# Split-precision convolution products widened from one context chunk to two, with the pair products shared between GpSimd and ScalarE and the probability-transpose buffer moved into the arena

A Trainium2 kernel in raw Bass, reviewed for correctness before it was run.

## The reference

~~~python
import numpy as np
import jax
import jax.numpy as jnp
def _softmax(x, axis=-1):
    return jax.nn.softmax(x, axis=axis)
def _gelu(x):
    return jax.nn.gelu(x, approximate=True)
def _silu(x):
    return jax.nn.silu(x)
def _sigmoid(x):
    return jax.nn.sigmoid(x)
def _layernorm(x, axis=-1, eps=1e-05):
    m = jnp.mean(x, axis=axis, keepdims=True)
    v = jnp.var(x, axis=axis, keepdims=True)
    return (x - m) / jnp.sqrt(v + eps)
def _scatter_add(tgt, idx, src, axis=0):
    return tgt.at[idx].add(src)
def _segment_sum(src, seg, n):
    return jax.ops.segment_sum(src, seg, n)
kernel_name = 'mk_decoder_preln_d1_seqx_r4_aa304b'
def setup_inputs(seed: int=0):
    np.random.seed(seed)
    _w = jnp.asarray
    def _rec_inputs():
        import jax
        import jax.numpy as jnp
        _rk = jax.random.key(seed)
        x = 0.0003765 + 1 * jax.random.normal(jax.random.fold_in(_rk, 1), (16, 256, 512), jnp.float32)
        _lenS = 256 - jax.random.randint(jax.random.fold_in(_rk, 7), (16,), 0, max(1, 256 // 4) + 1, jnp.int32)
        _lenS2 = 256 - jax.random.randint(jax.random.fold_in(_rk, 8), (16,), 0, max(1, 256 // 4) + 1, jnp.int32)
        _ctx_2048P = jax.random.normal(jax.random.fold_in(_rk, 11), (16, 16, 512), jnp.float32)
        _ctx_2048c = jax.random.dirichlet(jax.random.fold_in(_rk, 511), 0.3 * jnp.ones((16,), jnp.float32), (16, 256))
        _ctx_2048t = jnp.einsum('bsk,bkd->bsd', _ctx_2048c, _ctx_2048P)
        _ctx_2048t = _ctx_2048t * jax.lax.rsqrt(jnp.mean(jnp.square(_ctx_2048t)) + 1e-12) * 0.953939
        ctx_2048 = -0.000292821 + 1.00034 * (_ctx_2048t + 0.3 * jax.random.normal(jax.random.fold_in(_rk, 611), (16, 256, 512), jnp.float32))
        return (x, ctx_2048)
    x, ctx_2048 = _rec_inputs()
    def _L0_attn_setup():
        import jax, jax.numpy as jnp
        import numpy as np
        import math
        B, T = (4, 256)
        D_MODEL = 512
        HEAD_DIM = 64
        N_HEADS = 32
        N_KV = 8
        Q_MULT = N_HEADS // N_KV
        SLIDING_WINDOW = 128
        CAUSAL = True
        SM_SCALE = 1.0 / math.sqrt(HEAD_DIM)
        ROPE_THETA = 150000.0
        SCALING = 32.0
        NTK_ALPHA = 1.0
        NTK_BETA = 32.0
        ICL = 256
        def _rope_cos_sin(t_len):
            d_half = HEAD_DIM // 2
            freq = ROPE_THETA ** (np.arange(0, HEAD_DIM, 2, dtype=np.float32) / HEAD_DIM)
            concentration = 0.1 * math.log(SCALING) + 1.0
            low = d_half * math.log(ICL / (NTK_BETA * 2 * math.pi)) / math.log(ROPE_THETA)
            high = d_half * math.log(ICL / (NTK_ALPHA * 2 * math.pi)) / math.log(ROPE_THETA)
            interpolation = 1.0 / (SCALING * freq)
            extrapolation = 1.0 / freq
            ramp = np.clip((np.arange(d_half, dtype=np.float32) - low) / (high - low), 0.0, 1.0)
            mask = 1.0 - ramp
            inv_freq = interpolation * (1.0 - mask) + extrapolation * mask
            freqs = np.outer(np.arange(t_len, dtype=np.float32), inv_freq)
            return (jnp.asarray(np.cos(freqs) * concentration, jnp.float32), jnp.asarray(np.sin(freqs) * concentration, jnp.float32))
        def _apply_rope(x, cos, sin):
            x1, x2 = jnp.split(x, 2, axis=-1)
            return jnp.concatenate([x1 * cos - x2 * sin, x2 * cos + x1 * sin], axis=-1)
        key = jax.random.key(seed)
        ks = jax.random.split(key, 6)
        qkv_dim = HEAD_DIM * (N_HEADS + 2 * N_KV)
        return {'x': jax.random.normal(ks[0], (B, T, D_MODEL), jnp.float32), 'qkv_w': jax.random.normal(ks[1], (qkv_dim, D_MODEL), jnp.float32) * 0.02, 'qkv_b': jax.random.normal(ks[2], (qkv_dim,), jnp.float32) * 0.02, 'out_w': jax.random.normal(ks[3], (D_MODEL, N_HEADS * HEAD_DIM), jnp.float32) * 0.02, 'out_b': jax.random.normal(ks[4], (D_MODEL,), jnp.float32) * 0.02, 'sinks': jax.random.normal(ks[5], (N_HEADS,), jnp.float32) * (1.0 / math.sqrt(HEAD_DIM))}
    _L0_attn_all = _L0_attn_setup()
    _L0_attn_in = {k: v for k, v in _L0_attn_all.items() if k in ('qkv_w', 'qkv_b', 'out_w', 'out_b', 'sinks')}
    del _L0_attn_all
    def _L0_xattn_setup():
        import jax, jax.numpy as jnp
        import numpy as np
        key = jax.random.key(seed)
        k1, k2, k3, k4, k5 = jax.random.split(key, 5)
        B, D_MODEL, L = (2, 256, 512)
        HEAD_DIM = 8
        H = D_MODEL // HEAD_DIM
        return {'k': jax.random.normal(k1, (B, D_MODEL, L), dtype=jnp.float32), 'v': jax.random.normal(k2, (B, D_MODEL, L), dtype=jnp.float32), 'q': jax.random.normal(k3, (B, D_MODEL, L), dtype=jnp.float32), 'ssm_kernel': jax.random.normal(k4, (H, L), dtype=jnp.float32), 'D': jax.random.normal(k5, (H,), dtype=jnp.float32), 'head_dim': HEAD_DIM}
    _L0_xattn_all = _L0_xattn_setup()
    _L0_xattn_in = {k: v for k, v in _L0_xattn_all.items() if k in ('ssm_kernel', 'D')}
    del _L0_xattn_all
    def _L0_ffn_setup():
        import math
        import jax, jax.numpy as jnp
        import numpy as np
        DIM = 512
        RANK = 8
        B, T = (4, 1024)
        def _orthogonal(key, n):
            a = jax.random.normal(key, (n, n), dtype=jnp.float32)
            q, r = jnp.linalg.qr(a)
            q = q * jnp.sign(jnp.diagonal(r))[None, :]
            return q
        key = jax.random.key(seed)
        kx, kf = jax.random.split(key)
        x = jax.random.normal(kx, (B, T, DIM), dtype=jnp.float32)
        fkeys = jax.random.split(kf, RANK)
        factors = jnp.stack([_orthogonal(fkeys[r], DIM) * (r + 1) ** (-0.5) for r in range(RANK)])
        bias = jnp.zeros((DIM,), dtype=jnp.float32)
        return {'x': x, 'factors': factors, 'bias': bias}
    _L0_ffn_all = _L0_ffn_setup()
    _L0_ffn_in = {k: v for k, v in _L0_ffn_all.items() if k in ('factors', 'bias')}
    del _L0_ffn_all
    return {'x': x, 'ctx_2048': ctx_2048, 'L0_attn_qkv_w': _L0_attn_in['qkv_w'], 'L0_attn_qkv_b': _L0_attn_in['qkv_b'], 'L0_attn_out_w': _L0_attn_in['out_w'], 'L0_attn_out_b': _L0_attn_in['out_b'], 'L0_attn_sinks': _L0_attn_in['sinks'], 'L0_xattn_ssm_kernel': _L0_xattn_in['ssm_kernel'], 'L0_xattn_D': _L0_xattn_in['D'], 'L0_ffn_factors': _L0_ffn_in['factors'], 'L0_ffn_bias': _L0_ffn_in['bias']}
def reference(x, ctx_2048, L0_attn_qkv_w, L0_attn_qkv_b, L0_attn_out_w, L0_attn_out_b, L0_attn_sinks, L0_xattn_ssm_kernel, L0_xattn_D, L0_ffn_factors, L0_ffn_bias):
    import jax
    import jax.numpy as jnp
    def _L0_attn_ref(x, qkv_w, qkv_b, out_w, out_b, sinks):
        import jax, jax.numpy as jnp
        import numpy as np
        import math
        B, T = (4, 256)
        D_MODEL = 512
        HEAD_DIM = 64
        N_HEADS = 32
        N_KV = 8
        Q_MULT = N_HEADS // N_KV
        SLIDING_WINDOW = 128
        CAUSAL = True
        SM_SCALE = 1.0 / math.sqrt(HEAD_DIM)
        ROPE_THETA = 150000.0
        SCALING = 32.0
        NTK_ALPHA = 1.0
        NTK_BETA = 32.0
        ICL = 256
        def _rope_cos_sin(t_len):
            d_half = HEAD_DIM // 2
            freq = ROPE_THETA ** (np.arange(0, HEAD_DIM, 2, dtype=np.float32) / HEAD_DIM)
            concentration = 0.1 * math.log(SCALING) + 1.0
            low = d_half * math.log(ICL / (NTK_BETA * 2 * math.pi)) / math.log(ROPE_THETA)
            high = d_half * math.log(ICL / (NTK_ALPHA * 2 * math.pi)) / math.log(ROPE_THETA)
            interpolation = 1.0 / (SCALING * freq)
            extrapolation = 1.0 / freq
            ramp = np.clip((np.arange(d_half, dtype=np.float32) - low) / (high - low), 0.0, 1.0)
            mask = 1.0 - ramp
            inv_freq = interpolation * (1.0 - mask) + extrapolation * mask
            freqs = np.outer(np.arange(t_len, dtype=np.float32), inv_freq)
            return (jnp.asarray(np.cos(freqs) * concentration, jnp.float32), jnp.asarray(np.sin(freqs) * concentration, jnp.float32))
        def _apply_rope(x, cos, sin):
            x1, x2 = jnp.split(x, 2, axis=-1)
            return jnp.concatenate([x1 * cos - x2 * sin, x2 * cos + x1 * sin], axis=-1)
        Bv, Tv, _ = x.shape
        qkv = x @ qkv_w.T + qkv_b
        q = qkv[..., :N_HEADS * HEAD_DIM].reshape(Bv, Tv, N_KV, Q_MULT, HEAD_DIM)
        k = qkv[..., N_HEADS * HEAD_DIM:(N_HEADS + N_KV) * HEAD_DIM].reshape(Bv, Tv, N_KV, HEAD_DIM)
        v = qkv[..., (N_HEADS + N_KV) * HEAD_DIM:].reshape(Bv, Tv, N_KV, HEAD_DIM)
        cos, sin = _rope_cos_sin(Tv)
        q = _apply_rope(q, cos[:, None, None, :], sin[:, None, None, :])
        k = _apply_rope(k, cos[:, None, :], sin[:, None, :])
        logits = jnp.einsum('bqhmd,bkhd->bhmqk', q, k) * SM_SCALE
        i = jnp.arange(Tv)[:, None]
        j = jnp.arange(Tv)[None, :]
        mask = jnp.zeros((Tv, Tv), dtype=bool)
        if CAUSAL:
            mask = mask | (j > i)
        if SLIDING_WINDOW > 0:
            mask = mask | (j <= i - SLIDING_WINDOW)
        logits = jnp.where(mask, -jnp.inf, logits)
        m = jnp.max(logits, axis=-1, keepdims=True)
        e = jnp.exp(logits - m)
        s = sinks.reshape(N_KV, Q_MULT)[None, :, :, None, None]
        exp_sink = jnp.exp(s - m)
        w = e / (jnp.sum(e, axis=-1, keepdims=True) + exp_sink)
        out = jnp.einsum('bhmqk,bkhd->bqhmd', w, v).reshape(Bv, Tv, N_HEADS * HEAD_DIM)
        return out @ out_w.T + out_b
    def _L0_xattn_ref(k, v, q, ssm_kernel, D, head_dim):
        import jax, jax.numpy as jnp
        import numpy as np
        B, HD, L = k.shape
        H = HD // head_dim
        fft_size = 2 * L
        k_ = k.reshape(B, H, head_dim, L)
        v_ = v.reshape(B, H, head_dim, L)
        q_ = q.reshape(B, H, head_dim, L)
        kv = jnp.einsum('bhil,bhjl->bijhl', k_, v_)
        kv_f = jnp.fft.rfft(kv, n=fft_size)
        kernel_f = jnp.fft.rfft(ssm_kernel, n=fft_size)
        y = jnp.fft.irfft(kv_f * kernel_f, n=fft_size)[..., :L]
        out = y + kv * D[None, None, None, :, None]
        out = jnp.einsum('bijhl,bhil->bjhl', out, q_)
        out = jnp.transpose(out, (0, 2, 1, 3)).reshape(B, H * head_dim, L)
        return out.astype(k.dtype)
    def _L0_ffn_ref(x, factors, bias):
        import math
        import jax, jax.numpy as jnp
        import numpy as np
        DIM = 512
        RANK = 8
        B, T = (4, 1024)
        def _orthogonal(key, n):
            a = jax.random.normal(key, (n, n), dtype=jnp.float32)
            q, r = jnp.linalg.qr(a)
            q = q * jnp.sign(jnp.diagonal(r))[None, :]
            return q
        rank = factors.shape[0]
        mixed = jnp.einsum('btd,rde->bte', x, factors)
        mixed = mixed / math.sqrt(rank) + bias
        return mixed
    x = x + _L0_attn_ref(_layernorm(x, axis=-1), L0_attn_qkv_w, L0_attn_qkv_b, L0_attn_out_w, L0_attn_out_b, L0_attn_sinks)
    x = x + _L0_xattn_ref(ctx_2048, ctx_2048, _layernorm(x, axis=-1), L0_xattn_ssm_kernel, L0_xattn_D, 8)
    x = x + _L0_ffn_ref(_layernorm(x, axis=-1), L0_ffn_factors, L0_ffn_bias)
    return x
_drawn_inputs = setup_inputs
def setup_inputs(seed=0):
    import zlib
    import numpy as np
    out = dict(_drawn_inputs(seed))
    spreads = {'L0_ffn_bias': (0.0, 2.0)}
    factors = {'L0_attn_sinks': 42.323, 'L0_ffn_factors': 5.397}
    for name, (base, spread) in spreads.items():
        noise = np.random.default_rng([zlib.crc32(name.encode()), seed]).standard_normal(out[name].shape)
        drawn = base * np.exp(spread * noise) if base else spread * noise
        out[name] = jnp.asarray(drawn.astype(out[name].dtype))
    for name, factor in factors.items():
        out[name] = (out[name] * factor).astype(out[name].dtype)
    return out
~~~

## The kernel before

This version passed the check below.

Parts that the change does not touch are left out, as marked.

~~~python
import math
from collections import namedtuple
from contextlib import ExitStack
import numpy as np
import concourse.bass as bass
from concourse import mybir
F32 = mybir.dt.float32
I32 = mybir.dt.int32
F32R = mybir.dt.float32r
ALU = mybir.AluOpType
ACT = mybir.ActivationFunctionType
AX = mybir.AxisListType
P = 128
B, T, D = 16, 256, 512
NT = T // P
KD = D // P
HD = 64
NKV, QM = 8, 4
NH = NKV * QM
GS = NKV // 2
NU = QM + 2
NO = GS * QM // 2
SM_SCALE = 1.0 / math.sqrt(HD)
MASKED = 1.0e30
EPS = 1e-5
SK = P + T
CH, CD = 32, 8
RANK = 8
NPAIR = CD * (CD + 1) // 2
BG = 8
ALONE = 6
NBG = B // BG
NY = BG * NPAIR
PADW = P + D
TW = CH * PADW // P
Programs = namedtuple("Programs", "sync tensor scalar gpsimd vector")
def rope_tables():
    theta, scaling, alpha, beta, icl = 150000.0, 32.0, 1.0, 32.0, 256
    half = HD // 2
    freq = theta ** (np.arange(0, HD, 2, dtype=np.float32) / HD)
    conc = 0.1 * math.log(scaling) + 1.0
    low = half * math.log(icl / (beta * 2 * math.pi)) / math.log(theta)
    high = half * math.log(icl / (alpha * 2 * math.pi)) / math.log(theta)
    ramp = np.clip((np.arange(half, dtype=np.float32) - low) / (high - low), 0.0, 1.0)
    mask = 1.0 - ramp
    inv = 1.0 / (scaling * freq) * (1.0 - mask) + 1.0 / freq * mask
    ang = np.outer(np.arange(T, dtype=np.float32), inv)
    cos = (np.cos(ang) * conc).astype(np.float32)
    sin = (np.sin(ang) * conc).astype(np.float32)
    cos, sin = np.tile(cos.T, (GS, 1)), np.tile(sin.T, (GS, 1))
    key = np.stack([cos, -sin, sin], axis=1)
    return np.ascontiguousarray(np.stack([-SM_SCALE * key, key]).astype(np.float32))
def score_masks():
    q, k = np.arange(P)[:, None], np.arange(P)[None, :]
    later = np.where(k > q, MASKED, 0.0)
    return np.concatenate([later, np.zeros((P, P)), q > k, q <= k], axis=1).astype(np.float32)
def wait_apart(eng, passed, *waits):
    for s, v in waits:
        if not isinstance(v, int) or v > 0:
            eng.wait_ge(s, v)
    eng.sem_inc(passed, 1)
class Space:
    def __init__(self, nc, ctx):
        self.nc = nc
        self.big = 0
        self.moving = self.big + B * KD * T
        self.outer = self.moving + 8 * KD * T
        self.tables = self.outer + 3 * NO * D
        self.fsum = self.tables + 6 * T + 2 * GS * HD
        self.probs = self.fsum + KD * D
        self.pairs = self.probs + 8 * T
        words = self.pairs + 4 * NY
        ctx.enter_context(nc.sbuf_tensor("arena", [P, words], F32))
        self.base = nc.sbuf_base - 4 * words
        self.id_sb = ctx.enter_context(nc.sbuf_tensor("id_sb", [P, P], F32))
        self.queries = self.at("queries", self.big, B, KD, T)
        self.factors = self.at("factors", self.fsum, KD, D)
        self.banks = ctx.enter_context(nc.psum_tensor("banks", [P, 2 * KD, 512], F32))
    def at(self, name, first, *dims, dt=F32):
        return self.nc.alloc_sbuf_tensor_at(name, [P, *dims], dt, offset=self.base + 4 * first)
def attention_part(nc, ctx, space, conv, mix, x, wqkv, bqk, bv, wout, bout, sinks, rope, masks, ident, factors, ssm_pad,
                   dcoef, x1_dram, q2_dram, pad_dram, x1_stored, x1t_stored, qk_done, v_done, m_ready, sin_ready, v_ready,
                   qr_ready, masked, pt_masked, ot_lo, out_done, x1_ready, x1t_evac, f_in, tap_out, one_added):
    part_dram = nc.dram_tensor("x_part_rows", [B, T, D], F32).ap()
    xt_dram = nc.dram_tensor("xt_split", [B, 2, P, KD * T], F32).ap()
    def sb(name, shape, dt=F32):
        return ctx.enter_context(nc.sbuf_tensor(name, shape, dt))
    def sem(name):
        return ctx.enter_context(nc.semaphore(name))
    wh = space.at("wh", space.big, NU, KD, T, dt=F32R)
    wl = space.at("wl", space.big + NU * KD * T, NU, KD, T, dt=F32R)
    wol = space.at("wol", space.big + 2 * NU * KD * T, NO, D, dt=F32R)
    woh = space.at("woh", space.outer, NO, D, dt=F32R)
    oTh = space.at("oTh", space.outer + NO * D, 2, NO, T, dt=F32R)
    oTl = space.at("oTl", space.outer + 2 * NO * D, 2, NO, T, dt=F32R)
    xTh = space.at("xTh", space.moving, 2, KD, T, dt=F32R)
    xTl = space.at("xTl", space.moving + 2 * KD * T, 2, KD, T, dt=F32R)
    m1 = space.at("m1", space.moving + 4 * KD * T, 2, 2, T)
    m2 = space.at("m2", space.moving + 5 * KD * T, 2, 2, T)
    qT = space.at("qT", space.moving + 6 * KD * T, 2, 2, T)
    kT = space.at("kT", space.moving + 7 * KD * T, 2, 2, T)
    rope_sb = space.at("rope_sb", space.tables, 2, 3, T)
    bv_sb = space.at("bv_sb", space.tables + 6 * T, 2, GS * HD)
    fsum, id_sb = space.factors, space.id_sb
    bqk_sb = sb("bqk_sb", [P, 2, QM + 1, 2])
    bo_sb = sb("bo_sb", [P, D])
    sink_sb = sb("sink_sb", [P, NH])
    mask_sb = sb("mask_sb", [P, 4 * P])
    x_in = sb("x_in", [P, NT, D])
    xn = sb("xn", [P, NT, D])
    stats = sb("stats", [P, NT, 6])
    mv = sb("mv", [P, NT, 2])
    veps = sb("veps", [P, NT])
    rstd = sb("rstd", [P, NT])
    mhalf = sb("mhalf", [P, NT])
    vv = sb("vv", [P, 2, NT, GS * HD])
    pr = space.at("pr", space.probs, 4, 2, T)
    mx = sb("mx", [P, 4, 2 * NT])
    sk = sb("sk", [P, 4, 2 * NT])
    es = sb("es", [P, 4, 2 * NT])
    ac = sb("ac", [P, 4, 2 * NT])
    den = sb("den", [P, 4, 2 * NT])
    rden = sb("rden", [P, 4, 2 * NT])
    pT = sb("pT", [P, 2, 2, SK])
    xb = sb("xb", [P, NT, D])
    x1 = sb("x1", [P, NT, D])
    x1n = xn
    x1T = x_in[:].rearrange("p t d -> p (t d)").rearrange("p (c n) -> p c n", c=KD)
    st2 = sb("st2", [P, NT, 6])
    mv2 = sb("mv2", [P, NT, 2])
    ve2 = sb("ve2", [P, NT])
    rs2 = sb("rs2", [P, NT])
    taps = sb("taps", [P, TW])
    tap_h = sb("tap_h", [P, TW], F32R)
    tap_l = sb("tap_l", [P, TW], F32R)
    through = sb("through", [P, 1])
    sP = space.banks[:, 0:GS]
    wP, pP, vP, oP = [space.banks[:, GS + i] for i in range(4)]
    def flat(a):
        return a.rearrange("p a n -> p (a n)")
    first_raw = [flat(x1[:]), flat(xb[:]), pr[:, 0:2].rearrange("p s a n -> p (s a n)"),
                 pr[:, 2:4].rearrange("p s a n -> p (s a n)")]
    second_raw = [flat(x_in[:]), flat(xn[:])]
    c_in = sem("c_in")
    id_in = sem("id_in")
    rope_in = sem("rope_in")
    mask_landed = sem("mask_landed")
    passed = sem("passed")
    raw_in = [sem(f"raw_in{i}") for i in range(4)]
    raw2_in = [sem(f"raw2_in{i}") for i in range(2)]
    hi_done = sem("hi_done")
# ... lines 152 to 186 left out
    NCONST = 4
    NM, HM = 2 * B // 2, B // 2
    NS = NU + NO // 2
# ... lines 190 to 193 left out
    class Body:
        def __init__(self, m, sweep, number=None):
            self.m, self.sweep, self.number = m, sweep, number
            self.first = number == 0
            self.drain = number == NM
            self.joint = number == HM
        def here(self, p, lag):
            n = p - lag
            return not (self.first and n < 0) and not (self.drain and n >= 0)
        def window(self, p):
            return 2 * self.m + p // 4
# ... lines 205 to 207 left out
    def fresh(y, p):
        return y.sweep == 0 and not (y.number == HM - 1 and p >= 4)
    def x_after(y, p):
        return y.sweep == 0 and y.number != HM - 1
    def x_next(y, p, j):
        return p % 4 in (1, 2) and j == 0 and fresh(y, p)
    def late(y, lag, p):
        if y.number is None:
            return y.sweep == 1
        return 2 * y.number + p // 4 - lag >= B
    X1_AT = {2: 0, 4: 1}
    X1_LAST = {2: 0, 3: 1}
    def x1_here(y, p, j):
        tiles = X1_LAST if y.drain and p >= 4 else X1_AT
        return tiles.get(2 * (p % 4) + j) if late(y, 3, p) else None
    UNIT_AT = {0: 0, 1: 1, 3: 2, 5: 3, 6: 4, 7: 5}
    V_UNIT = 4
    def unit_of(p, j):
        return UNIT_AT.get(2 * (p % 4) + j)
    def unit_bank(y, p, n):
        return oP if y.first and p < 4 and n not in (0, V_UNIT) else wP
    def rope_index(n):
        return n if n < V_UNIT else n - 1
    RESIDUAL_AT = {3: 0, 7: 1}
    PARTS_AT = {1: [1], 2: [2, 3], 3: [4], 4: [5, 6], 5: [7], 7: [0]}
    def residual_tile(y, p, j):
        return None if y.first else RESIDUAL_AT.get(2 * (p % 4) + j)
    def parts_of(y, p, j):
        sl = 2 * (p % 4) + j
        if y.first and p < 7 or y.drain and p == 7 and j == 1:
            return []
        return PARTS_AT.get(sl, [])
    def split_now(y, p, j):
        k = 2 * p + j
        if y.first and k < NS - 2:
            return [(2 + k, 2 + k)]
        if y.number == HM - 1 and k in (9, 10, 12, 14, 15):
# ... lines 245 to 252 left out
    def split_last(y, p, j):
        k = 2 * p + j - 1
        if y.first or y.number == 1 and k < 0:
            return []
        if k < 0:
# ... lines 258 to 272 left out
    def sync(sp):
# ... lines 274 to 374 left out
        sp.dma_start(q2_dram[B - 1], x1T).then_inc(x1t_stored, 16)
    def tensor(pe):
        pe.wait_ge(id_in, 16)
        def x_transposes(v, t, bank=wP):
# ... lines 379 to 531 left out
    def scalar(act):
        def split_high(i, n):
            src, landed, count = raw_of(i)
            act.wait_ge(landed, count)
            if i >= NS and n < NU:
                if n == V_UNIT:
# ... lines 538 to 540 left out
            elif i >= NS:
                act.wait_ge(out_done, 8 * (B - 1) + 4 + n - NU + 1)
            act.copy(placed(n, wh, woh), src).then_inc(hi_done, 1)
        def x_high(v, s, t, saves, bank=wP):
            act.wait_ge(xt_done, 2 * v + t + 1)
            wait(act, qk_done, (QM + 1) * (v - 1))
            wait(act, v_done, v - 1)
            wait(act, xt_saved[s], 32 * saves)
            act.copy(xTh[:, s, :, t * P:(t + 1) * P], bank[:].rearrange("p (c n) -> p c n", c=KD)).then_inc(xt_hi, 1)
        def bent(y, p, i, bank):
            v = y.window(p)
# ... lines 552 to 571 left out
        def p_evac(y, p, j):
            h = 16 * y.m + 2 * (p - 3) + j
            act.wait_ge(pt_done, h + 1)
            wait(act, pv_done, h - 1)
            act.copy(pT[:, j, :, 0:P], pP[:].rearrange("p (a k) -> p a k", a=2)[:, :, 0:P]).then_inc(pt_evac, 1)
        def o_high(y, u, j):
            h = 16 * y.m + 2 * u + j
            c = 2 * (u % 4) + j
            act.wait_ge(pv_done, h + 1)
            wait(act, out_done, 8 * (y.window(u) - 2) + 4 + c // 2 + 1)
            act.copy(oTh[:, (u // 4) % 2, c], vP[:, 0:T]).then_inc(ot_hi, 1)
        def x1_evac(r, t, bank=wP):
            n = 2 * (r - B) + t
            act.wait_ge(x1t_done, n + 1)
            wait(act, x1t_stored, 16 * (r - B))
            act.copy(x1T[:, :, t * P:(t + 1) * P], bank[:].rearrange("p (c n) -> p c n", c=KD)).then_inc(x1t_evac, 1)
        act.dma_start(id_sb[:], ident).then_inc(id_in, 16)
        split_high(0, 0)
# ... lines 590 to 593 left out
        def body(y):
            for p in range(8):
# ... lines 596 to 616 left out
                if y.number == 1 and p == 0:
                    act.wait_ge(tap_added, 1)
                    act.copy(tap_h[:], taps[:]).then_inc(tap_hi, 1)
                if y.drain and p in (4, 6):
                    conv.first_queries(act, p // 2 - 2)
# ... lines 622 to 626 left out
    def gpsimd(pool):
# ... lines 628 to 632 left out
        def rotate(y, p, i):
# ... lines 634 to 637 left out
            if y.first and p == 0 and i == 0:
                pool.wait_ge(rope_in, 48)
            pool.tensor_tensor(m2[:, s], m2[:, s], rope_sb[:, 1 if i == 0 else 0, 1:3], ALU.mult).then_inc(sin_ready, 1)
            pool.wait_ge(sin_ready, (QM + 1) * v + i + 1)
            pool.wait_ge(m_ready, (QM + 1) * v + i + 1)
# ... lines 643 to 649 left out
        def sinks_shifted(y, p, j):
# ... lines 651 to 655 left out
            pool.tensor_tensor(sk[:, s, :].rearrange("p (a t) -> p a t", a=2), mx[:, s, :].rearrange("p (a t) -> p a t", a=2),
                               sink_sb[:, head:head + 2].unsqueeze(2).broadcast_to([P, 2, NT]), ALU.add).then_inc(sk_ready, 1)
        power(veps, rstd, ve_ready, rstd_ready, 1)
        def split_low(i, n):
# ... lines 660 to 703 left out
    def vector(dve):
        def layernorm_stats(src, st, t, chain):
            dve.bn_stats(st[:, t, :], src[:, t, :]).then_inc(chain, 1)
        def layernorm_spread(st, mvv, ve, chain, n, ready):
# ... lines 708 to 711 left out
            dve.wait_ge(chain, 3 * n + 3)
            dve.tensor_scalar(ve[:], mvv[:, :, 1], EPS, None, ALU.add).then_inc(ready, 1)
        def layernorm_end(dst, src, mvv, rs, done, t):
            dve.tensor_scalar(dst[:, t, :], src[:, t, :], mvv[:, t, 0:1], rs[:, t:t + 1],
                              ALU.subtract, ALU.mult).then_inc(done, 1)
        def ln1_stats(v, t):
            if t == 0:
# ... lines 719 to 744 left out
        def v_evac(y, p):
# ... lines 746 to 748 left out
            dve.tensor_tensor(vv[:, p // 4], wP[:].rearrange("p (t n) -> p t n", t=NT),
                              bv_sb[:, y.sweep].unsqueeze(1).broadcast_to([P, NT, GS * HD]), ALU.add).then_inc(v_ready, 1)
        def mask_min(y, p, j):
            h = 16 * y.m + 2 * (p - 2) + j
            s = (2 * p + j) % 4
            pair = slice(2 * j, 2 * j + 2)
            wait_apart(dve, passed, (mask_landed, 16), (s_done, 8 * y.m + p - 1), (pt_done, h - 3), (es_ready, h - 3))
            dve.copy_predicated(sP[:, pair, 2 * P:3 * P], mask_sb[:, 0:P].bitcast(I32).unsqueeze(1).broadcast_to([P, 2, P]),
                                sP[:, pair, P:2 * P]).then_inc(merged, 1)
            for t in range(NT):
# ... lines 759 to 765 left out
        def divide(y, u, j):
# ... lines 767 to 773 left out
            quarters = pr[:, s].rearrange("p a (t k) -> p (a t) k", t=NT)
            dve.tensor_tensor(quarters, quarters, rden[:, s].unsqueeze(2).broadcast_to([P, 2 * NT, P]), ALU.mult).then_inc(pn_ready, 1)
        def mask_transposed(y, p, j):
            h = 16 * y.m + 2 * (p - 3) + j
            dve.wait_ge(pt_evac, h + 1)
            wait(dve, pv_done, h - 1)
            src = pP[:].rearrange("p (a k) -> p a k", a=2)[:, :, P:2 * P]
            dve.tensor_tensor(pT[:, j, :, P:SK].rearrange("p a (u q) -> p a u q", u=2),
                              src.unsqueeze(2).broadcast_to([P, 2, 2, P]),
                              mask_sb[:, 2 * P:4 * P].rearrange("p (u q) -> p u q", u=2).unsqueeze(1).broadcast_to([P, 2, 2, P]),
                              ALU.mult).then_inc(pt_masked, 1)
        def o_low(y, u, j):
            h = 16 * y.m + 2 * u + j
# ... lines 787 to 819 left out
        def body(y):
            for p in range(8):
                for j in range(2):
                    for i, n in split_last(y, p, j):
                        split_low(i, n)
                    if y.drain and p == 5 and j == 1:
                        conv.first_sums(dve)
                    if residual_tile(y, p, j) is not None:
                        residual(y, p, residual_tile(y, p, j))
                    u, jj = (p - 3, 1) if j == 0 else (p - 2, 0)
# ... lines 830 to 833 left out
                    n = unit_of(p, j)
                    early = 2 * (p % 4) + j in (1, 3) and not fresh(y, p) and not y.drain
                    if early:
                        mask_min(y, p, j)
                    if n is not None and not y.drain:
                        if y.first and n == V_UNIT and p < 4:
                            dve.wait_ge(c_in, 16 * NCONST)
                        if n == V_UNIT:
# ... lines 842 to 844 left out
                    if x_next(y, p, j):
                        x_low(y.window(p) + 1, (p // 4 + 1) % 2, p % 4 - 1)
                    if y.here(p, 2) and not early:
                        mask_min(y, p, j)
                    u, jj = (p - 4, 1) if j == 0 else (p - 3, 0)
# ... lines 850 to 852 left out
                    if sl in (4, 6) and x_after(y, p):
                        ln1_stats(y.window(p) + 2, (sl - 4) // 2)
                    if y.first and p == 0:
                        for t in range(NT):
                            if j == 0:
                                ln1_stats(1, t)
                            else:
                                ln1_end(1, t)
                    elif sl in (0, 1) and fresh(y, p):
                        ln1_end(y.window(p) + 1, sl)
                    if sl == 4 and late(y, 2, p):
                        ln2_stats(y.window(p) - 2, 0)
                    if sl == 0 and late(y, 3, p):
                        ln2_stats(y.window(p) - 3, 1)
                    if sl in (1, 2) and late(y, 3, p):
                        ln2_end(y.window(p) - 3, sl - 1)
                    if y.first:
                        for i, n in split_now(y, p, j):
                            if n < NU:
                                split_low(i, n)
                if y.drain and p >= 4:
                    mix.factors_low(dve, p - 4)
        bodies(body)
        ln2_stats(2 * B - 1, 1)
        for t in range(NT):
            ln2_end(2 * B - 1, t)
    return Programs(sync, tensor, scalar, gpsimd, vector)
def conv_part(nc, ctx, space, ctx_in, pad_dram, q2_dram, x1t_stored, qk_done, v_done, m_ready, sin_ready, v_ready, qr_ready,
              masked, pt_masked, ot_lo, out_done, x1_ready, x1t_evac, tap_out, one_added, res_ready, res_placed):
    def sem(name):
        return ctx.enter_context(nc.semaphore(name))
    kk = space.at("kk", space.tables, 2, KD, 12, BG)
    tap = space.at("tap", space.tables + 2 * KD * 12 * BG, 2, D)
    kv = space.at("kv", space.moving, 2, KD, NY)
    qs = space.at("qs", space.moving + 2304, 2, KD, 12, BG)
    res = space.at("res", space.moving + 3072, 2, KD, CD * BG)
    terms = space.at("terms", space.moving + 5632, 2, KD, 5 * 8 * BG)
    tap_hi = space.at("conv_tap_hi", space.probs, 2, D, dt=F32R)
    tap_lo = space.at("conv_tap_lo", space.probs + 2 * D, 2, D, dt=F32R)
    kv_hi = space.at("kv_hi", space.pairs, 2, NY, dt=F32R)
    kv_lo = space.at("kv_lo", space.pairs + 2 * NY, 2, NY, dt=F32R)
    big = space.queries
    y = space.banks[:].rearrange("p (s c) n -> p s c n", s=2)
    conv_passed = sem("conv_passed")
    q_landed = [sem(f"q_landed{g}") for g in range(NBG)]
    kk_landed = [sem(f"kk_landed{i}") for i in range(2)]
    tap_landed = [sem(f"tap_landed{i}") for i in range(2)]
    kv_ready = sem("kv_ready")
    kv_hi_ready = sem("kv_hi_ready")
    kv_lo_ready = sem("kv_lo_ready")
    qs_ready = sem("qs_ready")
    conv_done = sem("conv_done")
    terms_ready = sem("terms_ready")
    three_added = sem("three_added")
    two_added = sem("two_added")
    NCU = NBG * CH
    NQK, NV = 2 * B * (QM + 1), 2 * B
    order = [(0, h) for h in range(ALONE)] + [(bg, h) for h in range(ALONE, CH) for bg in range(NBG)] + \
            [(1, h) for h in range(ALONE)]
    group = [g for g in range(ALONE)] + [ALONE + i // NBG for i in range(NBG * (CH - ALONE))] + \
            [CH + g for g in range(ALONE)]
    opening = [group.index(g) for g in range(CH + ALONE)]
    finished = [max(u for u in range(NCU) if order[u][0] == bg) + 1 for bg in range(NBG)]
    def where(u):
        return order[u][0], order[u][1], u % 2
    def split(u):
        return ALONE <= u < NCU - ALONE
    def taps_landed(u):
        g = group[u]
        return 16 * sum(3 if split(opening[k]) else 1 for k in range(g % 2, g + 1, 2))
    def diagonals(i, h, columns):
        return bass.AP(tensor=pad_dram.tensor, offset=(i * CH + h) * PADW, ap=[[1, P], [1, columns]])
    def wait(eng, s, value):
        if value > 0:
            eng.wait_ge(s, value)
    def projected(eng):
        eng.wait_ge(qk_done, NQK)
        eng.wait_ge(v_done, NV)
    def load_contexts(sp, u):
        bg, h, s = where(u)
        wait(sp, kv_ready, u - 1)
        sp.dma_start(kk[:, s], ctx_in[bg, h]).then_inc(kk_landed[s], 16)
    def load_taps(sp, u):
        h, g = order[u][1], group[u]
        if u != opening[g]:
            return
        if g > 1:
            sp.wait_ge(conv_done, opening[g - 1])
        whole = D - P if split(u) else D
        sp.dma_start(tap[:, g % 2, 0:whole], diagonals(0, h, whole)).then_inc(tap_landed[g % 2], 16)
        if split(u):
            for i, part in ((1, tap_hi), (2, tap_lo)):
                sp.dma_start(part[:, g % 2].bitcast(F32), diagonals(i, h, D)).then_inc(tap_landed[g % 2], 16)
    def load(sp, u):
        load_contexts(sp, u)
        load_taps(sp, u)
    def load_queries(sp, b):
        sp.wait_ge(x1t_stored, 16 * (b + 1))
        sp.dma_start(big[:, b], q2_dram[b]).then_inc(q_landed[b // BG], 16)
    def first_loads(sp):
        sp.wait_ge(tap_out, 48)
        sp.wait_ge(m_ready, NQK)
        sp.wait_ge(sin_ready, NQK)
        sp.wait_ge(v_ready, NV)
        load(sp, 0)
        load(sp, 1)
        projected(sp)
        for b in range(BG + BG // 2):
            load_queries(sp, b)
    def more_loads(sp):
        load(sp, 2)
        load_contexts(sp, 3)
    def sync(sp):
        load_taps(sp, 3)
        for u in range(4, NCU):
            load(sp, u)
            if u == 4:
                sp.wait_ge(out_done, 8 * NV)
            for b in {4: (12, 13), 5: (14,), 6: (15,)}.get(u, ()):
                load_queries(sp, b)
    def pairs(pool, u):
        s = u % 2
        pool.wait_ge(kk_landed[s], 16 * (u // 2 + 1))
        wait(pool, conv_done, u - 1)
        n = 8 * BG
        k0 = kk[:, s, :, 0:8, :].rearrange("p c i b -> p c (i b)")
        row = k0.ap[1][0]
        shifted = bass.AP(tensor=k0.tensor, offset=k0.offset, ap=[list(k0.ap[0]), [row, KD], [BG, 4], [1, n]])
        pool.tensor_tensor(kv[:, s, :, 0:4 * n].rearrange("p c (d n) -> p c d n", d=4),
                           k0.unsqueeze(2).broadcast_to([P, KD, 4, n]), shifted, ALU.mult)
        pool.tensor_tensor(kv[:, s, :, 4 * n:NY],
                           kk[:, s, :, 0:4, :].rearrange("p c i b -> p c (i b)"),
                           kk[:, s, :, 4:8, :].rearrange("p c i b -> p c (i b)"), ALU.mult).then_inc(kv_ready, 1)
    def first_pairs(pool, u):
        if u == 0:
            projected(pool)
        pairs(pool, u)
    def pairs_high(act, u):
        act.wait_ge(kv_ready, u + 1)
        act.copy(kv_hi[:, u % 2], kv[:, u % 2, 0, :]).then_inc(kv_hi_ready, 1)
    def pairs_low(pool, u):
        pool.wait_ge(kv_hi_ready, u - ALONE + 1)
        pool.tensor_tensor(kv_lo[:, u % 2], kv[:, u % 2, 0, :], kv_hi[:, u % 2].bitcast(F32),
                           ALU.subtract).then_inc(kv_lo_ready, 1)
    def last_sum(pool, u):
        n, s = CD * BG, u % 2
        pool.wait_ge(one_added, u + 1)
        wait(pool, res_placed, u - 1)
        pool.tensor_tensor(res[:, s], terms[:, s, :, n:2 * n], terms[:, s, :, 2 * n:3 * n], ALU.add).then_inc(res_ready, 1)
    def gpsimd(pool):
        for u in range(NCU):
            if u + 2 < NCU:
                pairs(pool, u + 2)
            if u > 0:
                last_sum(pool, u - 1)
            if split(u + 2):
                pairs_low(pool, u + 2)
    def last_result(pool):
        last_sum(pool, NCU - 1)
    def fetch(act, u):
        bg, h, s = where(u)
        wait_apart(act, conv_passed, (q_landed[bg], 16 * BG), (terms_ready, u - 1))
        mine = big[:, bg * BG:(bg + 1) * BG, :, :]
        act.copy(qs[:, s, :, 0:8, :], mine[:, :, :, h * CD:h * CD + 8].rearrange("p b c i -> p c i b"))
        act.copy(qs[:, s, :, 8:12, :], mine[:, :, :, h * CD:h * CD + 4].rearrange("p b c i -> p c i b")).then_inc(qs_ready, 1)
    def place(act, u):
        bg, h, s = where(u)
        wait_apart(act, conv_passed, (q_landed[bg], 16 * BG), (res_ready, u + 1))
        act.copy(big[:, bg * BG:(bg + 1) * BG, :, h * CD:h * CD + CD].rearrange("p b c i -> p c i b"),
                 res[:, s].rearrange("p c (i b) -> p c i b", i=CD)).then_inc(res_placed, 1)
    def first_queries(act, u):
        if u == 0:
            projected(act)
        fetch(act, u)
    def scalar(act):
        for u in range(NCU):
            if 1 <= u < NCU - 1:
                fetch(act, u + 1)
            if split(u + 2):
                pairs_high(act, u + 2)
            if u > 0:
                place(act, u - 1)
    def last_place(act):
        place(act, NCU - 1)
    def products(pe, u):
        s = u % 2
        k = group[u] % 2
        pe.wait_ge(tap_landed[k], taps_landed(u))
        pe.wait_ge(kv_ready, u + 1)
        if split(u):
            pe.wait_ge(kv_lo_ready, u - ALONE + 1)
        wait(pe, one_added, u - 1)
        for c in range(KD):
            if u == 1 and c == KD - 1:
                pe.wait_ge(x1_ready, 2 * NV)
            if u == 2 and c == 2:
                pe.wait_ge(x1t_evac, 2 * B)
            for d in range(c + 1):
                block = slice(d * P, (d + 1) * P)
                if c == d and split(u):
                    for n, (a, b) in enumerate([(tap_hi, kv_hi), (tap_hi, kv_lo), (tap_lo, kv_hi)]):
                        last = pe.matmul(y[:, s, c, 0:NY], a[:, k, block], b[:, s], start=(d == 0 and n == 0), stop=(n == 2))
                else:
                    last = pe.matmul(y[:, s, c, 0:NY], tap[:, k, block], kv[:, s, c - d, :],
                                     start=(d == 0), stop=(d == c))
        last.then_inc(conv_done, 1)
    def first_products(pe):
        pe.wait_ge(masked, 8 * NV)
        products(pe, 0)
    def second_products(pe):
        pe.wait_ge(x1t_evac, 2 * B - 2)
        pe.wait_ge(pt_masked, 8 * NV)
        pe.wait_ge(ot_lo, 8 * NV)
        products(pe, 1)
    def tensor(pe):
        for u in range(2, NCU):
            products(pe, u)
    def unit_terms(dve, u):
        n, s = CD * BG, u % 2
        if u == 0:
            dve.wait_ge(qr_ready, NQK)
        dve.wait_ge(qs_ready, u + 1)
        wait(dve, res_ready, u - 1)
        dve.wait_ge(conv_done, u + 1)
        yy = y[:, s, :, 0:NY]
        q0 = qs[:, s, :, 0:8, :].rearrange("p c i b -> p c (i b)")
        tt = terms[:, s]
        rows = list(tt.ap[0])
        row = [5 * n, KD]
        def at(first, *dims):
            return bass.AP(tensor=tt.tensor, offset=tt.offset + first, ap=[rows, row, *dims])
        dve.tensor_tensor(at(0, [n + BG, 4], [1, n]), yy[:, :, 0:4 * n].rearrange("p c (d n) -> p c d n", d=4),
                          q0.unsqueeze(2).broadcast_to([P, KD, 4, n]), ALU.mult)
        dve.tensor_tensor(at(4 * n + 4 * BG, [1, 4 * BG]), yy[:, :, 4 * n:NY], q0[:, :, 0:4 * BG], ALU.mult)
        dve.tensor_tensor(at(n, [n + BG, 4], [1, BG]), yy[:, :, 4 * n:NY].rearrange("p c (a b) -> p c a b", a=4),
                          qs[:, s, :, 4:8, :], ALU.mult)
        qd = qs[:, s, :, 1:2, :]
        shifted = bass.AP(tensor=qd.tensor, offset=qd.offset, ap=[list(qd.ap[0]), [12 * BG, KD], [BG, 3], [1, n]])
        dve.tensor_tensor(y[:, s, :, NY:NY + 3 * n].rearrange("p c (d n) -> p c d n", d=3),
                          yy[:, :, n:4 * n].rearrange("p c (d n) -> p c d n", d=3),
                          shifted, ALU.mult).then_inc(terms_ready, 1)
    def unit_sums(dve, u):
        n, s = CD * BG, u % 2
        tt = terms[:, s]
        dve.wait_ge(terms_ready, u + 1)
        dve.tensor_tensor(y[:, s, :, 0:3 * n], tt[:, :, 0:3 * n], y[:, s, :, NY:NY + 3 * n],
                          ALU.add).then_inc(three_added, 1)
        dve.wait_ge(three_added, u + 1)
# ... lines 1101 to 1108 left out
    def vector(dve):
        for u in range(1, NCU - 1):
            unit_terms(dve, u)
            unit_sums(dve, u)
        unit_terms(dve, NCU - 1)
    def last_sums(dve):
        unit_sums(dve, NCU - 1)
    Conv = namedtuple("Conv", "first_loads more_loads first_pairs first_queries first_products second_products first_sums "
                              "last_sums last_result last_place finished sync tensor scalar gpsimd vector")
    return Conv(first_loads, more_loads, first_pairs, first_queries, first_products, second_products, first_sums,
                last_sums, last_result, last_place, finished, sync, tensor, scalar, gpsimd, vector)
def mix_part(nc, ctx, space, conv, x1_dram, bias, out, x1_stored, out_done, qk_done, qr_ready, f_in, one_added, res_placed):
    NV = B * NT
    def sb(name, shape):
        return ctx.enter_context(nc.sbuf_tensor(name, shape, F32))
    def sem(name):
        return ctx.enter_context(nc.semaphore(name))
    big = space.queries
    fsum = space.factors
    fl = space.at("fl", space.fsum, KD, D, dt=F32R)
    fh = space.at("fh", space.moving + 3584, KD, D, dt=F32R)
    xr = space.at("xr", space.outer, 2, NT, D)
    x2 = space.at("x2", space.outer + 2048, NT, D)
    x2b = space.at("x2b", space.outer + 3072, 4, D)
    xn3 = space.at("xn3", space.outer + 5120, NT, D)
    nTh = space.at("nTh", space.outer + 6144, NT, KD, P, dt=F32R)
    nTl = space.at("nTl", space.outer + 7168, NT, KD, P, dt=F32R)
    fin = space.at("fin", space.outer + 8192, NT, D)
    bias3 = space.at("bias3", space.outer + 9216, D)
# ... lines 1138 to 1170 left out
    def factors_high(act):
# ... lines 1172 to 1174 left out
        for c in range(KD):
            act.copy(fh[:, c], fsum[:, c]).then_inc(f_hi, 1)
    def factors_low(dve, c):
        dve.wait_ge(f_hi, c + 1)
# ... lines 1179 to 1187 left out
    def scalar(act):
        def evac(v, t):
            act.wait_ge(n_done, v + 1)
            wait(act, f_done, v - 1)
            act.copy(nTh[:, t], nP[t].rearrange("p (c n) -> p c n", c=KD)).then_inc(n_hi, 1)
        def normalise(v, t):
            act.wait_ge(shift3_ready, v + 1)
# ... lines 1195 to 1213 left out
    def gpsimd(pool):
# ... lines 1215 to 1217 left out
        for v in range(NV):
# ... lines 1219 to 1221 left out
            pool.wait_ge(rs3_ready, v + 1)
            pool.tensor_tensor(shift3[:, t:t + 1], nmean3[:, t:t + 1], rs3[:, t:t + 1], ALU.mult).then_inc(shift3_ready, 1)
            wait(pool, fin_ready, v - 3)
            pool.tensor_tensor(x2b[:, v % 4], x2[:, t], bias3[:], ALU.add).then_inc(x2b_ready, 1)
            if v == 1:
                conv.last_result(pool)
    def tensor(pe):
        for v in range(NV + 3):
            t, b = v % 2, v // 2
            if has(v, 0):
                if v < 2:
                    pe.wait_ge(one_added, NBG * CH - 1)
                pe.wait_ge(res_placed, conv.finished[b // BG])
                wait(pe, x2_ready, v - 1)
                for c in range(KD):
# ... lines 1237 to 1254 left out
    def vector(dve):
        def front(v):
# ... lines 1257 to 1267 left out
            dve.tensor_scalar(nmean3[:, t:t + 1], mv3[:, t, 0:1], -1.0, None, ALU.mult)
            dve.tensor_scalar(ve3[:, t:t + 1], mv3[:, t, 1:2], EPS, None, ALU.add).then_inc(ve3_ready, 1)
        def low(v):
            t = v % 2
# ... lines 1272 to 1274 left out
        for v in range(NV + 4):
# ... lines 1276 to 1281 left out
            if has(v, 4):
# ... lines 1283 to 1285 left out
                dve.scalar_tensor_tensor(fin[:, t], fP[t], 1.0 / math.sqrt(RANK), x2b[:, v % 4],
                                         ALU.mult, ALU.add).then_inc(fin_ready, 1)
            if has(v, 2) and v > 2:
                low(v - 2)
    Mix = namedtuple("Mix", "factors_high factors_low sync tensor scalar gpsimd vector")
    return Mix(factors_high, factors_low, sync, tensor, scalar, gpsimd, vector)
def decoder_layer(nc, x, ctxt, wqkv, bqk, bv, wout, bout, sinks, ssm_pad, dcoef, factors, bias, rope, masks, ident, out):
    x1_dram = nc.dram_tensor("x1_rows", [B, T, D], F32).ap()
    q2_dram = nc.dram_tensor("q2_cols", [B, P, KD, T], F32).ap()
    pad_dram = nc.dram_tensor("padded_taps", [3, P, TW], F32).ap()
    with ExitStack() as ctx:
        def sem(name):
            return ctx.enter_context(nc.semaphore(name))
# ... lines 1299 to 1385 left out
def kernel(**inputs):
# ... lines 1387 to 1390 left out
    args = {name: nc.dram_tensor(f"in_{name}", a.shape, mybir.dt.from_np(a.dtype), kind="ExternalInput").ap()
            for name, a in arrays.items()}
    out = nc.dram_tensor("out_rows", [B, T, D], F32, kind="ExternalOutput").ap()
# ... lines 1394 to 1397 left out
~~~

## The change

In the long-convolution stage, units 6 to 57 now use the three-term float32r hi/lo product for every block that multiplies context chunk 0 or 1, so fewer blocks go through plain float32 matmuls. `kv_hi` and `kv_lo` double to hold two chunks, and `pT` is laid over them because the two are never live together. GpSimd forms the unequal-index pairs in two halves, while ScalarE squares the equal-index ones. Chunks 0 and 1, which the matmuls now read only through their hi/lo copies, can be refilled without waiting for the unit two back.

~~~diff
--- before.py
+++ after.py
@@ -68,9 +68,9 @@
         self.tables = self.outer + 3 * NO * D
         self.fsum = self.tables + 6 * T + 2 * GS * HD
         self.probs = self.fsum + KD * D
         self.pairs = self.probs + 8 * T
-        words = self.pairs + 4 * NY
+        words = self.pairs + 8 * NY
         ctx.enter_context(nc.sbuf_tensor("arena", [P, words], F32))
         self.base = nc.sbuf_base - 4 * words
         self.id_sb = ctx.enter_context(nc.sbuf_tensor("id_sb", [P, P], F32))
         self.queries = self.at("queries", self.big, B, KD, T)
@@ -120,9 +120,9 @@
     es = sb("es", [P, 4, 2 * NT])
     ac = sb("ac", [P, 4, 2 * NT])
     den = sb("den", [P, 4, 2 * NT])
     rden = sb("rden", [P, 4, 2 * NT])
-    pT = sb("pT", [P, 2, 2, SK])
+    pT = space.at("pT", space.pairs, 2, 2, SK)
     xb = sb("xb", [P, NT, D])
     x1 = sb("x1", [P, NT, D])
     x1n = xn
     x1T = x_in[:].rearrange("p t d -> p (t d)").rearrange("p (c n) -> p c n", c=KD)
@@ -888,17 +888,20 @@
     res = space.at("res", space.moving + 3072, 2, KD, CD * BG)
     terms = space.at("terms", space.moving + 5632, 2, KD, 5 * 8 * BG)
     tap_hi = space.at("conv_tap_hi", space.probs, 2, D, dt=F32R)
     tap_lo = space.at("conv_tap_lo", space.probs + 2 * D, 2, D, dt=F32R)
-    kv_hi = space.at("kv_hi", space.pairs, 2, NY, dt=F32R)
-    kv_lo = space.at("kv_lo", space.pairs + 2 * NY, 2, NY, dt=F32R)
+    kv_hi = space.at("kv_hi", space.pairs, 2, 2, NY, dt=F32R)
+    kv_lo = space.at("kv_lo", space.pairs + 4 * NY, 2, 2, NY, dt=F32R)
     big = space.queries
     y = space.banks[:].rearrange("p (s c) n -> p s c n", s=2)
     conv_passed = sem("conv_passed")
     q_landed = [sem(f"q_landed{g}") for g in range(NBG)]
     kk_landed = [sem(f"kk_landed{i}") for i in range(2)]
     tap_landed = [sem(f"tap_landed{i}") for i in range(2)]
     kv_ready = sem("kv_ready")
+    kv_first_ready = sem("kv_first_ready")
+    kv_equal_ready = sem("kv_equal_ready")
+    kv_square_ready = sem("kv_square_ready")
     kv_hi_ready = sem("kv_hi_ready")
     kv_lo_ready = sem("kv_lo_ready")
     qs_ready = sem("qs_ready")
     conv_done = sem("conv_done")
@@ -930,16 +933,18 @@
         eng.wait_ge(v_done, NV)
     def load_contexts(sp, u):
         bg, h, s = where(u)
         wait(sp, kv_ready, u - 1)
+        if split(u - 2):
+            sp.wait_ge(kv_equal_ready, u - 2 - ALONE + 1)
         sp.dma_start(kk[:, s], ctx_in[bg, h]).then_inc(kk_landed[s], 16)
     def load_taps(sp, u):
         h, g = order[u][1], group[u]
         if u != opening[g]:
             return
         if g > 1:
             sp.wait_ge(conv_done, opening[g - 1])
-        whole = D - P if split(u) else D
+        whole = D - 2 * P if split(u) else D
         sp.dma_start(tap[:, g % 2, 0:whole], diagonals(0, h, whole)).then_inc(tap_landed[g % 2], 16)
         if split(u):
             for i, part in ((1, tap_hi), (2, tap_lo)):
                 sp.dma_start(part[:, g % 2].bitcast(F32), diagonals(i, h, D)).then_inc(tap_landed[g % 2], 16)
@@ -969,40 +974,76 @@
             if u == 4:
                 sp.wait_ge(out_done, 8 * NV)
             for b in {4: (12, 13), 5: (14,), 6: (15,)}.get(u, ()):
                 load_queries(sp, b)
+    def contexts(u):
+        k0 = kk[:, u % 2, :, 0:8, :].rearrange("p c i b -> p c (i b)")
+        row = k0.ap[1][0]
+        def later(first, apart, count, half):
+            c = 2 * half if half is not None else 0
+            n = KD if half is None else 2
+            return bass.AP(tensor=k0.tensor, offset=k0.offset + c * row + first * BG,
+                           ap=[list(k0.ap[0]), [row, n], [BG, count], [1, 8 * BG]])
+        return k0, later
     def pairs(pool, u):
         s = u % 2
         pool.wait_ge(kk_landed[s], 16 * (u // 2 + 1))
         wait(pool, conv_done, u - 1)
         n = 8 * BG
-        k0 = kk[:, s, :, 0:8, :].rearrange("p c i b -> p c (i b)")
-        row = k0.ap[1][0]
-        shifted = bass.AP(tensor=k0.tensor, offset=k0.offset, ap=[list(k0.ap[0]), [row, KD], [BG, 4], [1, n]])
+        k0, later = contexts(u)
         pool.tensor_tensor(kv[:, s, :, 0:4 * n].rearrange("p c (d n) -> p c d n", d=4),
-                           k0.unsqueeze(2).broadcast_to([P, KD, 4, n]), shifted, ALU.mult)
+                           k0.unsqueeze(2).broadcast_to([P, KD, 4, n]), later(0, 1, 4, None), ALU.mult)
         pool.tensor_tensor(kv[:, s, :, 4 * n:NY],
                            kk[:, s, :, 0:4, :].rearrange("p c i b -> p c (i b)"),
                            kk[:, s, :, 4:8, :].rearrange("p c i b -> p c (i b)"), ALU.mult).then_inc(kv_ready, 1)
+    def unequal_pairs(pool, u, half):
+        s, c = u % 2, slice(2 * half, 2 * half + 2)
+        pool.wait_ge(kk_landed[s], 16 * (u // 2 + 1))
+        if half or not split(u - 2):
+            pool.wait_ge(conv_done, u - 1)
+        n = 8 * BG
+        k0, later = contexts(u)
+        pool.tensor_tensor(kv[:, s, c, n:4 * n].rearrange("p c (d n) -> p c d n", d=3),
+                           k0[:, c].unsqueeze(2).broadcast_to([P, 2, 3, n]), later(1, 1, 3, half), ALU.mult)
+        pool.tensor_tensor(kv[:, s, c, 4 * n:NY],
+                           kk[:, s, c, 0:4, :].rearrange("p c i b -> p c (i b)"),
+                           kk[:, s, c, 4:8, :].rearrange("p c i b -> p c (i b)"),
+                           ALU.mult).then_inc(kv_ready if half else kv_first_ready, 1)
+    def equal_pairs(act, u, half):
+        s, c = u % 2, slice(2 * half, 2 * half + 2)
+        if not half:
+            act.wait_ge(kk_landed[s], 16 * (u // 2 + 1))
+        if not half and split(u - 2):
+            act.wait_ge(kv_lo_ready, u - 2 - ALONE + 1)
+        else:
+            act.wait_ge(conv_done, u - 1)
+        last = act.activation(kv[:, s, c, 0:8 * BG], kk[:, s, c, 0:8, :].rearrange("p c i b -> p c (i b)"), ACT.Square)
+        last.then_inc(kv_equal_ready if half else kv_square_ready, 1)
     def first_pairs(pool, u):
         if u == 0:
             projected(pool)
         pairs(pool, u)
     def pairs_high(act, u):
-        act.wait_ge(kv_ready, u + 1)
-        act.copy(kv_hi[:, u % 2], kv[:, u % 2, 0, :]).then_inc(kv_hi_ready, 1)
+        equal_pairs(act, u, 0)
+        act.wait_ge(kv_first_ready, u - ALONE + 1)
+        wait_apart(act, conv_passed, (kv_square_ready, u - ALONE + 1), (conv_done, u - 1))
+        act.copy(kv_hi[:, u % 2], kv[:, u % 2, 0:2, :]).then_inc(kv_hi_ready, 1)
+        equal_pairs(act, u, 1)
     def pairs_low(pool, u):
         pool.wait_ge(kv_hi_ready, u - ALONE + 1)
-        pool.tensor_tensor(kv_lo[:, u % 2], kv[:, u % 2, 0, :], kv_hi[:, u % 2].bitcast(F32),
+        pool.tensor_tensor(kv_lo[:, u % 2], kv[:, u % 2, 0:2, :], kv_hi[:, u % 2].bitcast(F32),
                            ALU.subtract).then_inc(kv_lo_ready, 1)
     def last_sum(pool, u):
         n, s = CD * BG, u % 2
         pool.wait_ge(one_added, u + 1)
         wait(pool, res_placed, u - 1)
         pool.tensor_tensor(res[:, s], terms[:, s, :, n:2 * n], terms[:, s, :, 2 * n:3 * n], ALU.add).then_inc(res_ready, 1)
     def gpsimd(pool):
         for u in range(NCU):
-            if u + 2 < NCU:
+            if split(u + 2):
+                unequal_pairs(pool, u + 2, 0)
+                unequal_pairs(pool, u + 2, 1)
+            elif u + 2 < NCU:
                 pairs(pool, u + 2)
             if u > 0:
                 last_sum(pool, u - 1)
             if split(u + 2):
@@ -1040,19 +1081,21 @@
         pe.wait_ge(tap_landed[k], taps_landed(u))
         pe.wait_ge(kv_ready, u + 1)
         if split(u):
             pe.wait_ge(kv_lo_ready, u - ALONE + 1)
+            pe.wait_ge(kv_equal_ready, u - ALONE + 1)
         wait(pe, one_added, u - 1)
         for c in range(KD):
             if u == 1 and c == KD - 1:
                 pe.wait_ge(x1_ready, 2 * NV)
             if u == 2 and c == 2:
                 pe.wait_ge(x1t_evac, 2 * B)
             for d in range(c + 1):
                 block = slice(d * P, (d + 1) * P)
-                if c == d and split(u):
+                if c - d < 2 and split(u):
                     for n, (a, b) in enumerate([(tap_hi, kv_hi), (tap_hi, kv_lo), (tap_lo, kv_hi)]):
-                        last = pe.matmul(y[:, s, c, 0:NY], a[:, k, block], b[:, s], start=(d == 0 and n == 0), stop=(n == 2))
+                        last = pe.matmul(y[:, s, c, 0:NY], a[:, k, block], b[:, s, c - d], start=(d == 0 and n == 0),
+                                         stop=(d == c and n == 2))
                 else:
                     last = pe.matmul(y[:, s, c, 0:NY], tap[:, k, block], kv[:, s, c - d, :],
                                      start=(d == 0), stop=(d == c))
         last.then_inc(conv_done, 1)
~~~

## The check

The check is the build for the chip, then a run in the instruction-level simulator with its race detector on. The run must end, and the outputs must be finite and agree with the reference within bounds. The ways it can end:

A. it passes
B. a data race: two accesses to the same memory (SBUF, PSUM or DRAM) that nothing orders, a PSUM bank conflict among them
C. a semaphore race: a wait that different increments can meet, or an increment or clear that is not ordered with a wait and can change what the wait sees
D. deadlock or hang: instructions wait on each other for ever, whether the build finds the cycle, the simulator stops, or the run times out
E. NaN or inf turns up in an output or on the way
F. wrong values: finite, but they differ from the reference by more than the check allows
G. a read of memory that was never written or still holds another tile's data, or an access out of bounds
H. the build refuses the kernel: no space, an operand or instruction that the hardware rules do not allow, or a check of the builder such as low-precision accumulation
I. the chip stops the program with an error

## The review, before the run

**Arena.** `pairs` starts at word 43008. `8 * NY` is 2304 words, and `pT` needs 2·2·384 = 1536, so it fits. The arena grows by 1152 words and a separate 1536-word `pT` disappears, so SBUF use falls.

**`pT` under `kv_hi`/`kv_lo`.** `kv_hi` is first written for u = 6. `o_high` has also waited for `pv_done`. DVE's writes to `pT` reach this point through `pt_masked`. GpSimd's `kv_lo` write follows `kv_hi_ready`. Safe.

**Products.** With `c - d < 2` split, the plain branch has d ≤ c−2 ≤ 1, so it needs 2P tap columns. That matches `whole = D - 2 * P`.
- c = 0 and c = 1 start on the first split matmul.
- c = 2 and c = 3 start on a plain one.
- Every group stops only at `d == c and n == 2`.

`b[:, s, c - d]` stays in 0..1, and `last` is the final matmul.

**Pair layout.** `later(1, 1, 3, half)` offsets by `2*half*row + BG`, giving shifts 1 to 3 into columns 64:256. The shift-4 product fills 256:288, and the Square fills 0:64. ScalarE and GpSimd therefore write disjoint columns that together make 288. `later(0, 1, 4, None)` reproduces the old pattern.

**`kk` reuse.** `load_contexts(u)` waits for `kv_ready` ≥ u−1 and, when u−2 is split, for `kv_equal_ready`. Both increments come from half 1, after each engine's half-0 reads. The next DMA on `kk_landed[s]` cannot start before both engines have passed their waits.

**`kv` chunks 2 and 3.** Both half-1 writers wait `conv_done` ≥ u−1. TensorE waits `kv_ready` and `kv_equal_ready`.

**`kv` chunks 0 and 1.** After a split u−2 their only readers are `pairs_high` and `pairs_low`. ScalarE's half 0 waits `kv_lo_ready` for u−2. GpSimd has already waited for `kv_hi_ready` of u−2. For u = 6 and 7 both engines take the `conv_done` branch, because units 4 and 5 read chunks 0 and 1 directly. At u = 58 and 59 `pairs` waits `conv_done` again, and this covers ScalarE's squares through TensorE's wait.

**ScalarE reading its own square.** The `kv_square_ready` wait covers it. Rewriting `kv_hi[s]` is covered by `conv_done` ≥ u−1.

**Counts.** The 52 split units each give one increment to `kv_first_ready`, `kv_square_ready`, `kv_hi_ready`, `kv_equal_ready` and `kv_lo_ready`. All waits use u−6+1. `kv_ready` still rises once per unit, and each semaphore has one producing engine.

**Deadlock.** In trip w, ScalarE's `pairs_high(w+2)` needs products(w), `kv_lo` of w and GpSimd's half 0 of w+2. That half needs only contexts w+2, whose load needs work from trip w−2. `last_sum(w-1)` precedes `pairs_low(w+2)` on GpSimd and needs `place(w-3)`. No cycle.

**Numerics.** hi·hi + hi·lo + lo·hi was already in use for chunk 0. Extending it drops one more lo·lo term, which is negligible. Square with default scale and bias equals the old product.

**Least trusted place.** `unequal_pairs(u, 0)` overwrites columns of `kv[:, s, 0:2]` that GpSimd's own `pairs_low(u-2)` read, with no wait on `kv_lo_ready`. It is a write after a read on the same partitions by an in-order engine. Four other GpSimd instructions lie between: two from the half writes of u−1, then a `last_sum` and a `pairs_low`. Per the Trainium skill's GPSIMD Engine Reference, each Q7 core finishes its share before starting the next instruction. One that compared bounding ranges instead of exact columns could object to the concurrent Square.

Chances: A 78, B 12, C 1, D 3, E 1, F 2, G 1, H 2, I 0.

Forecast: A

## The result

The version passed the check. It also gave the right result on a Trainium2 chip.

## An earlier try

An earlier version of this change failed with a data race:

~~~text
RaceCondition: Single-core race (core 0)
READ(kv_53) without proper synchronization with prior op WRITE(kv_53) which is Activation instruction #2218, but this READ is only synchronized with Activation instructions through #2211.
Prior Instruction I-20545 : ACT Activation wait:S[conv_done]>=5 out=[dt.float32@kv_53_set:[[2304, 128], [288, 2], [1, 64]]] in=[dt.float32@kk_51_set:[[768, 128], [96, 2], [1, 64]], 0, 1, 0] func=ActivationFunctionType.Square 
Current Instruction I-20548 : ACT TensorCopy wait:S[conv_done]>=5 out=[dt.float32r@kv_hi_59_set:[[1152, 128], [1, 576]]] in=[dt.float32@kv_53_set:[[2304, 128], [1, 576]]]  update:S[kv_hi_ready]++1
~~~

From that version to this one:

~~~diff
--- before.py
+++ after.py
@@ -894,18 +894,19 @@
     big = space.queries
     y = space.banks[:].rearrange("p (s c) n -> p s c n", s=2)
     conv_passed = sem("conv_passed")
     q_landed = [sem(f"q_landed{g}") for g in range(NBG)]
     kk_landed = [sem(f"kk_landed{i}") for i in range(2)]
     tap_landed = [sem(f"tap_landed{i}") for i in range(2)]
     kv_ready = sem("kv_ready")
     kv_first_ready = sem("kv_first_ready")
     kv_equal_ready = sem("kv_equal_ready")
+    kv_square_ready = sem("kv_square_ready")
     kv_hi_ready = sem("kv_hi_ready")
     kv_lo_ready = sem("kv_lo_ready")
     qs_ready = sem("qs_ready")
     conv_done = sem("conv_done")
     terms_ready = sem("terms_ready")
     three_added = sem("three_added")
     two_added = sem("two_added")
     NCU = NBG * CH
     NQK, NV = 2 * B * (QM + 1), 2 * B
@@ -927,18 +928,20 @@
     def wait(eng, s, value):
         if value > 0:
             eng.wait_ge(s, value)
     def projected(eng):
         eng.wait_ge(qk_done, NQK)
         eng.wait_ge(v_done, NV)
     def load_contexts(sp, u):
         bg, h, s = where(u)
         wait(sp, kv_ready, u - 1)
+        if split(u - 2):
+            sp.wait_ge(kv_equal_ready, u - 2 - ALONE + 1)
         sp.dma_start(kk[:, s], ctx_in[bg, h]).then_inc(kk_landed[s], 16)
     def load_taps(sp, u):
         h, g = order[u][1], group[u]
         if u != opening[g]:
             return
         if g > 1:
             sp.wait_ge(conv_done, opening[g - 1])
         whole = D - 2 * P if split(u) else D
         sp.dma_start(tap[:, g % 2, 0:whole], diagonals(0, h, whole)).then_inc(tap_landed[g % 2], 16)
@@ -1008,28 +1011,27 @@
     def equal_pairs(act, u, half):
         s, c = u % 2, slice(2 * half, 2 * half + 2)
         if not half:
             act.wait_ge(kk_landed[s], 16 * (u // 2 + 1))
         if not half and split(u - 2):
             act.wait_ge(kv_lo_ready, u - 2 - ALONE + 1)
         else:
             act.wait_ge(conv_done, u - 1)
         last = act.activation(kv[:, s, c, 0:8 * BG], kk[:, s, c, 0:8, :].rearrange("p c i b -> p c (i b)"), ACT.Square)
-        if half:
-            last.then_inc(kv_equal_ready, 1)
+        last.then_inc(kv_equal_ready if half else kv_square_ready, 1)
     def first_pairs(pool, u):
         if u == 0:
             projected(pool)
         pairs(pool, u)
     def pairs_high(act, u):
         equal_pairs(act, u, 0)
         act.wait_ge(kv_first_ready, u - ALONE + 1)
-        wait(act, conv_done, u - 1)
+        wait_apart(act, conv_passed, (kv_square_ready, u - ALONE + 1), (conv_done, u - 1))
         act.copy(kv_hi[:, u % 2], kv[:, u % 2, 0:2, :]).then_inc(kv_hi_ready, 1)
         equal_pairs(act, u, 1)
     def pairs_low(pool, u):
         pool.wait_ge(kv_hi_ready, u - ALONE + 1)
         pool.tensor_tensor(kv_lo[:, u % 2], kv[:, u % 2, 0:2, :], kv_hi[:, u % 2].bitcast(F32),
                            ALU.subtract).then_inc(kv_lo_ready, 1)
     def last_sum(pool, u):
         n, s = CD * BG, u % 2
         pool.wait_ge(one_added, u + 1)
~~~

## Which parts matter

Each of these was run through the same check:

- the change without its part at lines 1004 to 1054 (from `if u + 2 < NCU:`) of the kernel before: was refused by the build ("AssertionError: matmul output free dimension mismatch: expected 576 (rhs free dimension), but got 288 /   line 1370, in decoder_layer: @block.tensor /   line 1373, in _: conv.tensor(pe)")

## Why

The version passed the build, the race detector and the comparison with the reference.

**ScalarE reading its own square.** The earlier try decides this place. It stopped at `READ(kv_53) without proper synchronization with prior op WRITE(kv_53)`, with both instructions on ScalarE. Both carried `wait:S[conv_done]>=5`, which is `u - 1` for u = 6, the first split unit. The Square wrote columns 0:64 of chunks 0 and 1, and the copy into `kv_hi` read all 576 words. Program order on one engine did not count as ordering for this read after write. The final version raises `kv_square_ready` from half 0. It waits before the copy with `wait_apart(act, conv_passed, (kv_square_ready, u - ALONE + 1), (conv_done, u - 1))`.

**Refill of `kk`.** `load_contexts` used to wait only for `kv_ready`, which GpSimd raises. ScalarE is now a second reader, and its half-1 Square of unit u-2 has nothing to do with that count. The same step added `sp.wait_ge(kv_equal_ready, u - 2 - ALONE + 1)`. By the code, the DMA could otherwise overwrite contexts that the Square still reads. This line was not tested on its own, and the earlier try shows only its first report.

**Chunks 0 and 1 of `kv`.** After a split unit u-2, TensorE reads them only as `kv_hi` and `kv_lo`.
- ScalarE's overwrite waits for `kv_lo_ready` of u-2.
- GpSimd's overwrite follows its own `pairs_low(u-2)`, which had waited for `kv_hi_ready`.
- For u = 6 and 7 the test `split(u - 2)` is false, so both engines take the `conv_done` wait. Units 4 and 5 still read these chunks directly. A fixed skip of that wait would lose this order (not run).

**Write after read inside GpSimd.** The detector accepted this.

**Chunks 2 and 3.** TensorE still reads them from `kv`, so both half-1 writers wait for `conv_done` at `u - 1`. TensorE waits for `kv_ready` from GpSimd and `kv_equal_ready` from ScalarE. The two engines write disjoint columns, 64:288 and 0:64.

**Shapes and accumulation.** The run with the part from line 1004 left out was refused with `expected 576 (rhs free dimension), but got 288`. The doubled `kv_hi` needs the index in `b[:, s, c - d]`. That run says nothing about ordering, because it never reached the simulator. The groups open once, at `d == 0`, and close at `stop=(d == c and n == 2)`. Plain blocks need only d of 0 or 1, so `whole = D - 2 * P` covers them.

**`pT` over `kv_hi` and `kv_lo`.** `pT` needs 1536 of the 2304 words at `space.pairs`. The first `kv_hi` write waits for `conv_done` at 5, behind all attention matmuls on TensorE.

The evidence does not settle which of the other new waits are strictly needed, nor whether the kernel became faster.

## On a chip

The chip run gave the right result, so the simulator's pass carried over here, though a right result cannot exclude a fault that depends on timing.

## The review in hindsight

The forecast was right. The step on which the evidence bears most is the line on ScalarE reading its own square, closed by `kv_square_ready`; the earlier try failed exactly there without that semaphore. The review gave the line one sentence and did not say why an in-order engine needs a wait on its own result, which was the most instructive point.

Its least trusted place, the GpSimd overwrite after `pairs_low(u-2)`, was a fair choice, and the detector accepted it.

One count is wrong. It says four GpSimd instructions lie between, "two from the half writes of u−1". Each `unequal_pairs` call issues two `tensor_tensor` instructions, so the two halves give four, and with `last_sum` and `pairs_low` there are six. The conclusion does not depend on the number.

## What to carry to other kernels

When one engine now produces a value that it also consumes, give the producing instruction its own semaphore and wait on it before the read; equal waits on a third engine's count did not satisfy the detector. This is one case: consecutive GpSimd instructions do not order its cores against each other, so there too check for a wait or an explicit drain between conflicting accesses. When a buffer gains a dimension, change every consumer's index in the same step; the build compares the matmul's free sizes, but a consumer whose sizes still agree would not be caught by that comparison.
